# A change to a kernel

A Trainium2 kernel in raw Bass. Each change is traced through the code before it is run; then its result is given, and at the end why.

## The inputs

The reference program's inputs, by name, type and shape:

~~~text
x: float32 [4, 1024, 256]
ctx_768: float32 [4, 64, 192]
L0_xattn_Wq: float32 [256, 256]
L0_xattn_bq: float32 [256]
L0_xattn_Wk: float32 [192, 256]
L0_xattn_bk: float32 [256]
L0_xattn_Wv: float32 [192, 256]
L0_xattn_bv: float32 [256]
L0_ffn_Wg: float32 [8, 256]
L0_ffn_W1: float32 [8, 256, 1024]
L0_ffn_b1: float32 [8, 1024]
L0_ffn_W2: float32 [8, 1024, 256]
L0_ffn_b2: float32 [8, 256]
~~~

## The kernel

This version passes the check below. Parts that the changes do not touch are left out, as marked.

~~~python
from contextlib import ExitStack
import concourse.bass as bass
from concourse import mybir
P = 128
F32 = mybir.dt.float32
F32R = mybir.dt.float32r
BF16 = mybir.dt.bfloat16
I32 = mybir.dt.int32
ALU = mybir.AluOpType
ACT = mybir.ActivationFunctionType
AX = mybir.AxisListType
EPS = 1e-5
ROUNDER = 12582912.0
TOP_K = 2
CAP_RATIO = 1.05
def upto(value):
    return max(value, 0) if isinstance(value, int) else value
def xattn_moe(nc, x, ctx, Wq, bq, Wk, bk, Wv, bv, Wg, W1, b1, W2, b2, out):
    B, S, D = x.shape
    T = B * S
    KEYS, CD = ctx.shape[1:]
    E, _, H = W1.shape
    C = int(round(TOP_K * T * CAP_RATIO / E))
    TILES = T // P
    PAIRS = TILES // 2
    PB = PAIRS // B
    KD = D // P
    HC = H // P
    CR = CD - P
    ST = -(-C // P)
    UT = 3
    UE = ST // UT
    LAST = (C - (ST - 1) * P + 1) // 2 * 2
    SLOTS = ST * P
    UNITS = E * UE
    BODY = 2 * UE
    ROW = D + E
    NT = E * ST
    KG = KEYS + E
    CH = 8
    EARLY = TILES - CH
    assert TILES == 4 * CH
    CHOICES = TOP_K * E
    assert KD == 2 and PB == 4 and ST % UT == 0 and UE == 3 and KEYS == 64 and P < CD <= 2 * P and TILES % 2 == 0
    with ExitStack() as stack:
        def sb(name, shape, dt=F32):
            return stack.enter_context(nc.sbuf_tensor(name, shape, dt))
        def sem(name):
            return stack.enter_context(nc.semaphore(name))
        rows_dram = nc.dram_tensor("rows_scratch", (T + P, ROW), F32).ap()
        bank = [stack.enter_context(nc.psum_tensor(f"bank{i}", [P, 512], F32)) for i in range(8)]
        ps_xT, ps_score, ps_pT, ps_att = bank[0], bank[1], bank[2], bank[3:5]
        ps_prefix, ps_total, ps_table = bank[5], bank[6], bank[7]
        ps_up, ps_turn, ps_y = bank[0:3], bank[3:5], bank[5:8]
        ident = sb("ident", [P, P])
        zeros = sb("zeros", [P, ROW])
# ... lines 57 to 59 left out
        unit_token = sb("unit_token", [P, BODY, UT], I32)
        w1_raw = sb("w1_raw", [P, KD, H])
        w2_raw = sb("w2_raw", [P, HC, D])
        w1_hi = [sb(f"w1_hi{i}", [P, KD, H], F32R) for i in range(2)]
        w1_lo = [sb(f"w1_lo{i}", [P, KD, H], F32R) for i in range(2)]
        w2_hi = [sb(f"w2_hi{i}", [P, HC, D], F32R) for i in range(2)]
        w2_lo = [sb(f"w2_lo{i}", [P, HC, D], F32R) for i in range(2)]
        b2_wide = sb("b2_wide", [P, 2, D])
        gathered = sb("gathered", [P, 3, UT, ROW])
        early = ExitStack()
        def tmp(name, shape, dt=F32):
            return early.enter_context(nc.sbuf_tensor(name, shape, dt))
# ... lines 72 to 77 left out
        before = tmp("before", [P, P], BF16)
# ... lines 79 to 134 left out
        same = tmp("same", [P, TILES, E])
# ... lines 136 to 143 left out
        over = tmp("over", [P, TOP_K, TILES])
# ... lines 145 to 156 left out
        gate_of = sb("gate_of", [P, 3, UT])
        in_hi = [sb(f"in_hi{i}", [P, KD, UT * P], F32R) for i in range(2)]
        in_lo = [sb(f"in_lo{i}", [P, KD, UT * P], F32R) for i in range(2)]
        h_f32 = sb("h_f32", [P, 3, UT * P])
        h_hi = [sb(f"h_hi{i}", [P, HC, UT * P], F32R) for i in range(2)]
        h_lo = [sb(f"h_lo{i}", [P, HC, UT * P], F32R) for i in range(2)]
        y_sum = sb("y_sum", [P, UT, D])
        y_out = sb("y_out", [P, UT, D])
        ctx_in, wk_in, wq_in, wv_in = sem("ctx_in"), sem("wk_in"), sem("wq_in"), sem("wv_in")
        bq_in, b1_in, wg_in = sem("bq_in"), sem("b1_in"), sem("wg_in")
        consts = sem("consts")
# ... lines 168 to 173 left out
        wvT_copied, vg_copied, values_zeroed, values_made = sem("wvT_copied"), sem("vg_copied"), sem("values_zeroed"), sem("values_made")
        pool_waits, act_waits, dve_waits, pe_waits = sem("pool_waits"), sem("act_waits"), sem("dve_waits"), sem("pe_waits")
        x_in = [sem(f"x_in{i}") for i in range(4)]
        xT_made, xT_copied, scores_made, scores_read = sem("xT_made"), sem("xT_copied"), sem("scores_made"), sem("scores_read")
# ... lines 178 to 194 left out
        w1_in, w2_in = sem("w1_in"), sem("w2_in")
        b2_in = [sem("b2_in0"), sem("b2_in1")]
        w1_hi_made, w1_lo_made, w2_hi_made, w2_lo_made = sem("w1_hi_made"), sem("w1_lo_made"), sem("w2_hi_made"), sem("w2_lo_made")
        rows_in = [sem(f"rows_in{i}") for i in range(3)]
        unit_token_made, gate_copied = sem("unit_token_made"), sem("gate_copied")
        turned, in_hi_made, in_lo_made = sem("turned"), sem("in_hi_made"), sem("in_lo_made")
        up_made, gelu_made, h_hi_made, h_lo_made = sem("up_made"), sem("gelu_made"), sem("h_hi_made"), sem("h_lo_made")
        down_made, y_summed, y_ready, y_added = sem("down_made"), sem("y_summed"), sem("y_ready"), sem("y_added")
        x_pairs = x.rearrange("b s d -> (b s) d").rearrange("(n t p) d -> n p t d", t=2, p=P)
        out_pairs = out[0:T, :].rearrange("(n t p) d -> n p t d", t=2, p=P)
        rows_batches = rows_dram[0:T, :].rearrange("(n t p) d -> n p t d", t=4, p=P)
        w1_view = W1.rearrange("e (k p) h -> e p k h", p=P)
        w2_view = W2.rearrange("e (c p) d -> e p c d", p=P)
        def one(view, i):
            if isinstance(i, int):
                return view[i]
            names = "abc"[:len(view.shape) - 1]
            return view[bass.ds(i, 1)].rearrange(f"o {' '.join(names)} -> (o {names[0]}) {' '.join(names[1:])}")
        def cols(ap, start, size):
            return ap[:, start:start + size] if isinstance(start, int) else ap[:, bass.ds(start, size)]
        def steps_of_part1(eng, step):
            for s in range(PB):
                step(0, s, [s - lag >= 0 for lag in range(5)])
            with eng.Fori(1, PAIRS // PB) as it:
                for j in range(PB):
                    step(it, j, [True] * 5)
            for s in range(PAIRS, PAIRS + PB):
                step(PAIRS // PB, s - PAIRS, [s - lag < PAIRS for lag in range(5)])
        def gates_due(it, j):
            return j % 2 == 1 and not (isinstance(it, int) and it == 0)
        def gate_batch(it, j):
            return 2 * it + (j - 3) // 2
        def steps_of_part3(eng, step):
            with eng.Fori(0, UNITS // BODY - 1) as it:
                for u in range(BODY):
                    step(it, u, False)
            for u in range(BODY):
                step(UNITS // BODY - 1, u, True)
        def scan_rows(buf):
            at = CHOICES * EARLY
            return ((buf[:, 0:at].rearrange("p (m t) -> p m t", m=CHOICES), EARLY),
                    (buf[:, at:at + CHOICES * (CH + 1)].rearrange("p (m t) -> p m t", m=CHOICES), CH + 1))
        def count_cols(ps, late):
            at = CHOICES * EARLY
            return ps[:, at:at + CHOICES * CH] if late else ps[:, 0:at]
        def tile_rows(u, j):
            return LAST if u % UE == UE - 1 and j == UT - 1 else P
        def unit_cols(u):
            return (UT - 1) * P + tile_rows(u, UT - 1)
# ... lines 244 to 248 left out
        def _(sp):
            def load_x(pair, ring):
                sp.dma_start(x_sb[:, ring, :, 0:D], one(x_pairs, pair)).then_inc(x_in[ring], 16)
            sp.dma_start(ctx_sb[:], ctx.rearrange("b k c -> (b k) c").rearrange("(n p) c -> p n c", p=P)).then_inc(ctx_in, 16)
            sp.dma_start(wk_sb[:, 0, 0:D], Wk[0:P, :]).then_inc(wk_in, 16)
            sp.dma_start(wk_sb[0:CR, 1, 0:D], Wk[P:CD, :]).then_inc(wk_in, 16)
            sp.dma_start(wq_sb[:], Wq.rearrange("(k p) h -> p k h", p=P)).then_inc(wq_in, 16)
            with nc.allow_non_contiguous_dma(reason="two columns of 128 biases"):
                sp.dma_start(bk_sb[:], bk.rearrange("(k p) -> p k", p=P)).then_inc(wk_in, 16)
                sp.dma_start(bq_sb[:], bq.rearrange("(k p) -> p k", p=P)).then_inc(bq_in, 16)
                sp.dma_start(bv_col[:], bv.rearrange("(k p) -> p k", p=P)).then_inc(wv_in, 16)
            sp.dma_start(wg_sb[:], Wg).then_inc(wg_in, 16)
            sp.dma_start(b1_sb[:], b1.rearrange("e (c p) -> (e c) p", p=P)).then_inc(b1_in, 16)
            load_x(0, 0)
            sp.dma_start(wv_sb[:, 0, 0:D], Wv[0:P, :]).then_inc(wv_in, 16)
            sp.dma_start(wv_sb[0:CR, 1, 0:D], Wv[P:CD, :]).then_inc(wv_in, 16)
            sp.dma_start(bv_sb[:, 0:D], bv.rearrange("(o d) -> o d", o=1).to_broadcast([P, D])).then_inc(wv_in, 16)
            sp.wait_ge(zeroed, 1)
            quarter = P // 4
            for i, stored in enumerate(x1_stored + rows_stored):
                sp.dma_start(rows_dram[T + i * quarter:T + (i + 1) * quarter, :], zeros[0:quarter, :]).then_inc(stored, 16)
            def load_w1(e):
                sp.dma_start(w1_raw[:], one(w1_view, e)).then_inc(w1_in, 16)
            def load_w2(e):
                sp.dma_start(w2_raw[:], one(w2_view, e)).then_inc(w2_in, 16)
            def load_b2(e, ring):
                sp.dma_start(b2_wide[:, ring], (b2[e:e + 1] if isinstance(e, int) else b2[bass.ds(e, 1)]).to_broadcast([P, D])).then_inc(b2_in[ring], 16)
            def step1(it, j, on):
                pair = 4 * it + j
                if on[0] and not (isinstance(it, int) and pair == 0):
                    sp.wait_ge(x1_made, upto(pair - 3))
                    load_x(pair, j)
                if on[4]:
                    sp.wait_ge(x1_made, pair - 3)
                    sp.dma_start(one(out_pairs, pair - 4), x1[:, j % 2, :, 0:D]).then_inc(x1_stored[j % 2], 16)
                if isinstance(it, int) and it == 0 and j == 3:
                    load_w1(0)
                    load_w2(0)
                    load_b2(0, 0)
            steps_of_part1(sp, step1)
            def step3(it, u, last):
                e = 2 * it + u // UE
                if last and u >= UE:
                    return
                if u % UE == 0:
                    sp.wait_ge(w1_hi_made, 4 * e + 4)
                    sp.wait_ge(w1_lo_made, 4 * e + 4)
                    load_w1(e + 1)
                    sp.wait_ge(w2_hi_made, 4 * e + 4)
                    sp.wait_ge(w2_lo_made, 4 * e + 4)
                    load_w2(e + 1)
                    sp.wait_ge(y_summed, UT * UE * e + 1)
                    load_b2(e + 1, (u // UE + 1) % 2)
            steps_of_part3(sp, step3)
            sp.wait_ge(y_added, 16 * (UT * UNITS + 1))
        @block.gpsimd
        def _(pool):
            n = 0
            def const(ins):
                nonlocal n
                n += 1
                ins.then_inc(consts, 1)
            small = dict(allow_small_or_imprecise_dtypes=True)
            pool.sem_inc(rows0_made, 1)
            pool.wait_ge(zeroed, 2)
            pool.dma_start(out[T:T + P, :], zeros[:, 0:D]).then_inc(y_added, 16)
            const(pool.affine_select(out=ident[:], in_=ones[:], compare_op=ALU.is_equal, fill=0.0, base=0, pattern=[[-1, P]], channel_multiplier=1))
            const(pool.memset(minus_half[:], -0.5))
            const(pool.iota(iota_slot[:], [[1, P], [0, CH]], base=0, channel_multiplier=0, **small))
# ... lines 318 to 333 left out
            def step1(it, j, on):
# ... lines 335 to 343 left out
                if on[3]:
# ... lines 345 to 348 left out
                    pool.tensor_scalar(var2[:, r], mv2[:, r, :, 1], 1.0, EPS, ALU.mult, ALU.add)
                    pool.tensor_scalar(nmean2[:, r], mv2[:, r, :, 0], -1.0, 0.0, ALU.mult, ALU.add).then_inc(var2_made, 1)
                    pool.wait_ge(var2_made, pair - 2)
                    pool.tensor_tensor(rstd2[:, r], var2[:, r], minus_half[:], ALU.pow).then_inc(rstd2_made, 1)
                    pool.wait_ge(rstd2_made, pair - 2)
                    pool.tensor_tensor(shift2[:, r], nmean2[:, r], rstd2[:, r], ALU.mult).then_inc(shift2_made, 1)
                    pool.wait_ge(shift2_made, pair - 2)
                    pool.wait_ge(rows_stored[ring // 2], 16 * (it + (j - 3) // 4 + 1))
                    pool.sem_inc(pool_waits, 1)
                    pool.tensor_scalar(rows[:, ring, 0], x1[:, r, 0], rstd2[:, r, 0:1], shift2[:, r, 0:1], ALU.mult, ALU.add).then_inc(rows0_made, 1)
            steps_of_part1(pool, step1)
            def w1_low(e, par):
                w1h, w1l, raw = (a[:].rearrange("p k (b h) -> p (k b) h", b=2) for a in (w1_hi[par], w1_lo[par], w1_raw))
                for b in range(4):
                    pool.wait_ge(w1_hi_made, 4 * e + b + 1)
                    pool.tensor_tensor(w1l[:, b], raw[:, b], w1h[:, b].bitcast(F32), ALU.subtract).then_inc(w1_lo_made, 1)
            def w2_low(e, par):
                w2h, w2l, raw = (a[:].rearrange("p (b c) d -> p b (c d)", b=4) for a in (w2_hi[par], w2_lo[par], w2_raw))
                for b in range(4):
                    pool.wait_ge(w2_hi_made, 4 * e + b + 1)
                    pool.tensor_tensor(w2l[:, b], raw[:, b], w2h[:, b].bitcast(F32), ALU.subtract).then_inc(w2_lo_made, 1)
            pool.wait_ge(w1_in, 16)
            w1_low(0, 0)
            pool.wait_ge(w2_in, 16)
            w2_low(0, 0)
            def gather(it, u):
                ring, index = u % 3, u % BODY
                unit = BODY * it + u
                pool.tensor_copy(unit_token[:, index], cols(slot_token, UT * unit, UT)).then_inc(unit_token_made, 1)
                pool.wait_ge(unit_token_made, unit + 1)
                pool.sem_inc(pool_waits, 1)
                for j in range(UT):
                    n_rows = tile_rows(u, j)
                    pool.indirect_dma_start(
                        gathered[0:n_rows, ring, j, :], None, rows_dram[:, :],
                        bass.IndirectOffsetOnAxis(ap=unit_token[0:n_rows, index, j:j + 1], axis=0),
                    ).then_inc(rows_in[ring], 16)
            for ring in range(2):
                pool.wait_ge(rows_stored[ring], 16 * (PAIRS // 4 + 1))
            for ring in range(2):
                pool.wait_ge(x1_stored[ring], 16 * (PAIRS // 2 + 1))
            pool.wait_ge(slots_ready, 1)
            for u in range(3):
                gather(0, u)
            def step3(it, u, last):
                unit = BODY * it + u
                e = 2 * it + u // UE
                par = (u // UE + 1) % 2
                if not last or u + 3 < BODY:
                    pool.wait_ge(turned, unit + 1)
                    pool.wait_ge(gate_copied, unit + 1)
                    gather(it, u + 3)
                if not last or u < UE:
                    if u % UE == 0:
                        w1_low(e + 1, par)
                    if u % UE == 1:
                        w2_low(e + 1, par)
                for j in range(UT):
                    n_rows, tile = tile_rows(u, j), UT * unit + j
                    pool.wait_ge(y_ready, tile + 2)
                    pool.wait_ge(y_added, 16 * (tile + 1))
                    pool.sem_inc(pool_waits, 1)
                    pool.indirect_dma_start(
                        out[:, :], bass.IndirectOffsetOnAxis(ap=unit_token[0:n_rows, u, j:j + 1], axis=0),
                        y_out[0:n_rows, j, :], None, compute_op=ALU.add,
                    ).then_inc(y_added, 16)
            steps_of_part3(pool, step3)
        @block.scalar
        def _(act):
            act.sem_inc(rows1_made, 1)
            act.wait_ge(ctxT_copied, 2)
            for n, part in ((0, P), (1, CR)):
                act.copy(ctxT_twice[0:part, n], ctxT[0:part, n, :].rearrange("p (b o k) -> p b o k", b=B, o=1).to_broadcast([part, B, 2, KEYS])).then_inc(ctxT_doubled, 1)
            def w1_high(e, par, b):
                w1h, raw = (a[:].rearrange("p k (b h) -> p (k b) h", b=2) for a in (w1_hi[par], w1_raw))
                act.copy(w1h[:, b], raw[:, b]).then_inc(w1_hi_made, 1)
            def w2_high(e, par, b):
                w2h, raw = (a[:].rearrange("p (b c) d -> p b (c d)", b=4) for a in (w2_hi[par], w2_raw))
                act.copy(w2h[:, b], raw[:, b]).then_inc(w2_hi_made, 1)
            def token_rows(chunk):
                for k in range(TOP_K):
                    act.wait_ge(tile_hot_made, 2 * chunk + k + 1)
                    act.wait_ge(hot_free, 2 * chunk + k + 1)
                    act.activation(tokens_hot[:, k, 0], tile_hot[:, k], ACT.Copy, scale=row1[:]).then_inc(token_rows_made, 1)
# ... lines 433 to 481 left out
            def input_high(it, u):
                unit, N = BODY * it + u, unit_cols(u)
                for k in range(KD):
                    act.wait_ge(turned, unit + 1)
                    act.wait_ge(up_made, upto(HC * (unit - 1) + 1))
                    act.copy(in_hi[u % 2][:, k, 0:N], ps_turn[k][:, 0:N]).then_inc(in_hi_made, 1)
            def gelu(it, u, c):
                unit, N = BODY * it + u, unit_cols(u)
                e, chunk = 2 * it + u // UE, HC * u + c
                n = HC * unit + c
                act.wait_ge(up_made, n + 2)
                act.wait_ge(h_lo_made, upto(n - 2))
                act.sem_inc(act_waits, 1)
                act.activation(h_f32[:, chunk % 3, 0:N], ps_up[chunk % 3][:, 0:N], ACT.Gelu, bias=cols(b1T, HC * e + c, 1)).then_inc(gelu_made, 1)
            act.wait_ge(small_copied, 3)
            input_high(0, 0)
            for c in range(HC):
                if c == HC // 2:
                    input_high(0, 1)
                gelu(0, 0, c)
            def step3(it, u, last):
                unit = BODY * it + u
                e, par = 2 * it + u // UE, (u // UE + 1) % 2
                for c in range(HC):
                    if not last or u + 1 < BODY:
                        gelu(it, u + 1, c)
                    if c % 2 == 1 and (not last or u < UE):
                        if u % UE == 0:
                            act.wait_ge(w1_in, 16 * (e + 2))
                            act.wait_ge(up_made, HC * unit + 1)
                            w1_high(e + 1, par, c // 2)
                        if u % UE == 1:
                            act.wait_ge(w2_in, 16 * (e + 2))
                            act.wait_ge(down_made, upto(UT * (unit - 1) + 1))
                            w2_high(e + 1, par, c // 2)
                if not last or u + 2 < BODY:
                    input_high(it, u + 2)
            steps_of_part3(act, step3)
        @block.vector
        def _(dve):
            for begun in (y_summed, y_ready):
                dve.sem_inc(begun, 1)
            dve.memset(zeros[:], 0.0).then_inc(zeroed, 1)
            dve.memset(ones[:], 1.0).then_inc(zeroed, 1)
            dve.memset(mean_w[:], 1.0 / D).then_inc(zeroed, 1)
# ... lines 527 to 564 left out
            def value_gates():
                dve.wait_ge(prep_pe, 9)
                dve.tensor_copy(wv_sb[:, 0, D:ROW], bank[4][:, 0:E]).then_inc(vg_copied, 1)
                dve.tensor_copy(wv_sb[0:CR, 1, D:ROW], bank[4][0:CR, E:2 * E]).then_inc(vg_copied, 1)
                dve.tensor_copy(bv_sb[:, D:ROW], bank[4][:, 2 * E:3 * E]).then_inc(vg_copied, 1)
            def values(b):
                dve.wait_ge(prep_pe, 10 + b)
                dve.wait_ge(vg_copied, 3)
                dve.wait_ge(values_zeroed, 1)
                for t in range(2):
                    half = slice(t * KEYS, (t + 1) * KEYS)
                    dve.tensor_tensor(v_sb[half, b, t], bank[5 + b % 3][half, 0:ROW], bv_sb[half], ALU.add).then_inc(values_made, 1)
            n = 0
            def then(ins, meanwhile=lambda: None):
                nonlocal n
                n += 1
                ins.then_inc(route, 1)
                meanwhile()
                dve.wait_ge(route, n)
            def choose(k, t0, t1, meanwhile=lambda step: None):
                def wide(ap):
                    return ap.rearrange("p (t o) -> p t o", o=1).to_broadcast([P, t1 - t0, E])
# ... lines 587 to 595 left out
            def slots(t0, t1, meanwhile=lambda step: None):
                late = t0 > 0
                total, prefix = count_cols(ps_total, late), count_cols(ps_prefix, late)
                (run, n_run), (keep, _) = scan_rows(running)[late], scan_rows(scan_keep)[late]
                dve.wait_ge(counts_made, late + 1)
                if late:
                    dve.tensor_copy(late_total[:, :, 0], scan_rows(running)[0][0][:, :, EARLY - 1])
                    then(dve.tensor_copy(late_total[:, :, 1:], total.rearrange("p (m t) -> p m t", m=CHOICES)))
                    total = late_total[:].rearrange("p m t -> p (m t)")
                then(dve.tensor_tensor_scan(run.rearrange("p m t -> p (m t)"), keep.rearrange("p m t -> p (m t)"), total, 0.0, ALU.mult, ALU.add), lambda: meanwhile(0))
                then(dve.tensor_tensor(place[:, :, t0:t1], run[:, :, n_run - (t1 - t0):], prefix.rearrange("p (m t) -> p m t", m=CHOICES), ALU.add), lambda: meanwhile(1))
                for k in range(TOP_K):
                    ins = dve.tensor_tensor(picked[:, k * E:(k + 1) * E, t0:t1], place[:, k * E:(k + 1) * E, t0:t1], hot[:, k, t0:t1].rearrange("p t e -> p e t"), ALU.mult)
                then(ins, lambda: meanwhile(2))
                for k in range(TOP_K):
                    ins = dve.tensor_reduce(count[:, k, t0:t1], picked[:, k * E:(k + 1) * E, t0:t1].rearrange("p e t -> p t e"), AX.X, ALU.add)
                then(ins)
                cut = slice(t0, t1)
                dve.tensor_scalar(over[:, :, cut], count[:, :, cut], float(C), 4.0 * NT, ALU.is_ge, ALU.mult)
                dve.scalar_tensor_tensor(out=slot[:, 0, cut], in0=choice[:, 0, cut], scalar=float(SLOTS), in1=count[:, 0, cut], op0=ALU.mult, op1=ALU.add)
                then(dve.scalar_tensor_tensor(out=slot[:, 1, cut], in0=choice[:, 1, cut], scalar=float(SLOTS), in1=count[:, 1, cut], op0=ALU.mult, op1=ALU.subtract))
                dve.tensor_scalar(slot[:, 0, cut], slot[:, 0, cut], float(SLOTS * E), None, ALU.add)
                then(dve.tensor_scalar(slot[:, 1, cut], slot[:, 1, cut], float(SLOTS * E + C - 1), None, ALU.add))
                then(dve.tensor_scalar(tile_f[:, :, cut], slot[:, :, cut], -(P - 1) / 2.0, 1.0 / P, ALU.add, ALU.mult))
                then(dve.tensor_scalar(tile_f[:, :, cut], tile_f[:, :, cut], ROUNDER, -ROUNDER, ALU.add, ALU.add))
                dve.scalar_tensor_tensor(out=slot_lo[:, :, cut], in0=tile_f[:, :, cut], scalar=-float(P), in1=slot[:, :, cut], op0=ALU.mult, op1=ALU.add)
                then(dve.tensor_tensor(tile_of[:, :, cut], tile_f[:, :, cut], over[:, :, cut], ALU.add))
            def of_chunk(row, chunk, size):
                return row[:, CH * chunk:CH * (chunk + 1)].rearrange("p (o n) -> p o n", o=1).to_broadcast([P, size, CH])
            def tile_ones(chunk, k):
                dve.wait_ge(hot_free, 2 * chunk + k + 1)
                dve.tensor_tensor(tile_hot[:, k], iota_tile[:], of_chunk(tile_of[:, k], chunk, NT), ALU.is_equal).then_inc(tile_hot_made, 1)
            def slot_ones(chunk, k):
                dve.tensor_tensor(slot_hot[:, k], iota_slot[:], of_chunk(slot_lo[:, k], chunk, P), ALU.is_equal)
            def tile_numbers(chunk, k):
                dve.wait_ge(tile_hot_made, 2 * chunk + k + 1)
                dve.tensor_tensor(tokens_hot[:, k, 1], tile_hot[:, k], of_chunk(tile_no, chunk, NT), ALU.mult).then_inc(hot_made, 1)
            def one_hots(chunk, k):
                tile_ones(chunk, k)
                slot_ones(chunk, k)
                tile_numbers(chunk, k)
# ... lines 637 to 738 left out
            slots(EARLY, TILES, lambda step: (tile_ones, slot_ones, tile_numbers)[step](2, 1))
            for k in range(TOP_K):
                one_hots(3, k)
            dve.wait_ge(table_made, 1)
            then(dve.tensor_copy(table[:].rearrange("p k a c -> p (k a c)"), ps_table[:, 0:4 * NT]))
            then(dve.scalar_tensor_tensor(out=table0[:], in0=table[:, :, 1], scalar=float(P), in1=table[:, :, 0], op0=ALU.mult, op1=ALU.add))
            then(dve.scalar_tensor_tensor(out=table1[:], in0=table0[:, 0], scalar=0.0, in1=table0[:, 1], op0=ALU.is_equal, op1=ALU.mult))
            then(dve.tensor_tensor(table1[:], table1[:], table0[:, 0], ALU.add))
            then(dve.scalar_tensor_tensor(out=table2[:], in0=table1[:], scalar=0.0, in1=trash[:], op0=ALU.is_equal, op1=ALU.mult))
            dve.scalar_tensor_tensor(out=slot_token[:], in0=table1[:], scalar=-1.0, in1=table2[:], op0=ALU.add, op1=ALU.add).then_inc(slots_ready, 1)
            def input_low(it, u):
                unit, N, ring = BODY * it + u, unit_cols(u), u % 3
                e = 2 * it + u // UE
                for k in range(KD):
                    dve.wait_ge(in_hi_made, KD * unit + k + 1)
                    dve.tensor_tensor(in_lo[u % 2][:, k, 0:N], ps_turn[k][:, 0:N], in_hi[u % 2][:, k, 0:N].bitcast(F32), ALU.subtract).then_inc(in_lo_made, 1)
                gate = gathered[:, ring, :, D + e:D + e + 1] if isinstance(e, int) else gathered[:, ring, :, bass.ds(D + e, 1)]
                dve.wait_ge(y_ready, upto(UT * (unit - 2) + 1))
                dve.tensor_copy(gate_of[:, ring], gate.rearrange("p j o -> p (j o)")).then_inc(gate_copied, 1)
            def hidden_parts(it, u, halfway=None):
                unit, N = BODY * it + u, unit_cols(u)
                dve.wait_ge(down_made, upto(UT * (unit - 1) + 1))
                def low(c):
                    chunk = HC * u + c
                    dve.wait_ge(h_hi_made, HC * unit + c + 1)
                    dve.tensor_tensor(h_lo[u % 2][:, c, 0:N], h_f32[:, chunk % 3, 0:N], h_hi[u % 2][:, c, 0:N].bitcast(F32), ALU.subtract).then_inc(h_lo_made, 1)
                for c in range(HC):
                    chunk = HC * u + c
                    if halfway and c == HC // 2:
                        halfway()
                    dve.wait_ge(gelu_made, HC * unit + c + 1)
                    dve.tensor_copy(h_hi[u % 2][:, c, 0:N], h_f32[:, chunk % 3, 0:N]).then_inc(h_hi_made, 1)
                    if c:
                        low(c - 1)
                low(HC - 1)
            input_low(0, 0)
            hidden_parts(0, 0, halfway=lambda: input_low(0, 1))
            def step3(it, u, last):
                unit, par = BODY * it + u, (u // UE) % 2
                if not last or u + 1 < BODY:
                    hidden_parts(it, u + 1)
                if not last or u + 2 < BODY:
                    input_low(it, u + 2)
                if u % UE == 0:
                    dve.wait_ge(b2_in[par], 16 * (it + 1))
                dve.wait_ge(y_added, 16 * (UT * unit + 1))
                for j in range(UT):
                    m, tile = tile_rows(u, j), UT * unit + j
                    dve.wait_ge(down_made, tile + 2)
                    dve.tensor_tensor(y_sum[0:m, j], ps_y[j][0:m, 0:D], b2_wide[0:m, par], ALU.add).then_inc(y_summed, 1)
                    dve.wait_ge(y_summed, tile + 2)
                    dve.tensor_scalar(y_out[0:m, j], y_sum[0:m, j], gate_of[0:m, u % 3, j:j + 1], None, ALU.mult).then_inc(y_ready, 1)
            steps_of_part3(dve, step3)
        @block.tensor
        def _(pe):
# ... lines 794 to 839 left out
            def value_gates():
                pe.wait_ge(wvT_copied, 1)
                pe.wait_ge(bv_wide_made, KD)
                for h in range(KD):
                    pe.matmul(bank[4][:, 0:E], wvT[:, h, 0:P], wgT[:, h, :], start=(h == 0), stop=(h == KD - 1))
                for h in range(KD):
                    pe.matmul(bank[4][0:CR, E:2 * E], wvT[:, h, P:CD], wgT[:, h, :], start=(h == 0), stop=(h == KD - 1))
                for h in range(KD):
                    ins = pe.matmul(bank[4][:, 2 * E:3 * E], bv_wide[:, h, :], wgT[:, h, :], start=(h == 0), stop=(h == KD - 1))
                ins.then_inc(prep_pe, 1)
# ... lines 850 to 907 left out
            def counts(t0, t1):
                late = t0 > 0
                pe.wait_ge(route, routed[late])
                for k in range(TOP_K):
                    half = slice(k * E * (t1 - t0), (k + 1) * E * (t1 - t0))
                    moving = hot[:, k, t0:t1].rearrange("p t e -> p e t")
                    pe.matmul(count_cols(ps_total, late)[:, half], ones_bf[:], moving, start=True, stop=True)
                    ins = pe.matmul(count_cols(ps_prefix, late)[:, half], before[:], moving, start=True, stop=True)
                ins.then_inc(counts_made, 1)
            def add_to_table(chunk, k):
                tokens = tokens_hot[:, k].rearrange("p a c n -> p n (a c)")
                pe.wait_ge(hot_made, 2 * chunk + k + 1)
                pe.wait_ge(token_rows_made, 2 * chunk + k + 1)
                for n in range(CH):
                    ins = pe.matmul(ps_table[:, 2 * k * NT:2 * (k + 1) * NT], slot_hot[:, k, :, n], tokens[:, n], start=False, stop=False, skip_group_check=True)
                ins.then_inc(hot_free, 1)
# ... lines 924 to 930 left out
            for chunk in range(2, TILES // CH):
                for k in range(TOP_K):
                    add_to_table(chunk, k)
            pe.matmul(ps_table[:, 0:4 * NT], zeros_bf[:, 0:P], zeros_bf[:], start=False, stop=True, skip_group_check=True).then_inc(table_made, 1)
            def turn(it, u):
                unit, ring = BODY * it + u, u % 3
                pe.wait_ge(rows_in[ring], 16 * UT * (2 * it + u // 3 + 1))
                pe.wait_ge(in_lo_made, KD * unit)
                for k in range(KD):
                    for j in range(UT):
                        m = tile_rows(u, j)
                        ins = pe.transpose(ps_turn[k][:, j * P:j * P + m], gathered[0:m, ring, j, k * P:(k + 1) * P], ident[0:m, 0:m])
                ins.then_inc(turned, 1)
            def up(it, u, halfway=None):
                unit, N, e, par = BODY * it + u, unit_cols(u), 2 * it + u // UE, (u // UE) % 2
                if u % UE == 0:
                    pe.wait_ge(w1_hi_made, 4 * e + 4)
                    pe.wait_ge(w1_lo_made, 4 * e + 4)
                for c in range(HC):
                    chunk, cut = HC * u + c, slice(c * P, (c + 1) * P)
                    to = ps_up[chunk % 3][:, 0:N]
                    if halfway and c == HC // 2:
                        halfway()
                    pe.wait_ge(gelu_made, upto(HC * unit + c - 2))
                    for k in range(KD):
                        hi, lo = in_hi[u % 2][:, k, 0:N], in_lo[u % 2][:, k, 0:N]
                        if c == 0:
                            pe.wait_ge(in_hi_made, KD * unit + k + 1)
                        pe.matmul(to, w1_hi[par][:, k, cut], hi, start=(k == 0), stop=False)
                        pe.matmul(to, w1_lo[par][:, k, cut], hi, start=False, stop=False)
                        if c == 0:
                            pe.wait_ge(in_lo_made, KD * unit + k + 1)
                        ins = pe.matmul(to, w1_hi[par][:, k, cut], lo, start=False, stop=(k == KD - 1))
                    ins.then_inc(up_made, 1)
            def down(it, u):
                unit, e, par = BODY * it + u, 2 * it + u // UE, (u // UE) % 2
                pe.wait_ge(y_summed, UT * unit + 1)
                if u % UE == 0:
                    pe.wait_ge(w2_hi_made, 4 * e + 4)
                    pe.wait_ge(w2_lo_made, 4 * e + 4)
                for j in range(UT):
                    m = tile_rows(u, j)
                    to = ps_y[j][0:m, 0:D]
                    for c in range(HC):
                        if j == 0:
                            pe.wait_ge(h_lo_made, HC * unit + c + 1)
                        hi, lo = (h[u % 2][:, c, j * P:j * P + m] for h in (h_hi, h_lo))
                        pe.matmul(to, hi, w2_hi[par][:, c, :], start=(c == 0), stop=False)
                        pe.matmul(to, hi, w2_lo[par][:, c, :], start=False, stop=False)
                        ins = pe.matmul(to, lo, w2_hi[par][:, c, :], start=False, stop=(c == HC - 1))
                    ins.then_inc(down_made, 1)
            turn(0, 0)
            up(0, 0, halfway=lambda: turn(0, 1))
            def step3(it, u, last):
                if not last or u + 1 < BODY:
                    up(it, u + 1)
                if not last or u + 2 < BODY:
                    turn(it, u + 2)
                down(it, u)
            steps_of_part3(pe, step3)
_INS = ["x", "ctx_768", "L0_xattn_Wq", "L0_xattn_bq", "L0_xattn_Wk", "L0_xattn_bk", "L0_xattn_Wv", "L0_xattn_bv",
        "L0_ffn_Wg", "L0_ffn_W1", "L0_ffn_b1", "L0_ffn_W2", "L0_ffn_b2"]
def kernel(**inputs):
# ... lines 994 to 999 left out
    for name in _INS:
        a = _np.ascontiguousarray(inputs[name])
        arrays[f"in_{name}_dram"] = a
        args.append(nc.dram_tensor(f"in_{name}_dram", a.shape, _mybir.dt.from_np(a.dtype), kind="ExternalInput").ap())
    B, S, D = inputs["x"].shape
    args.append(nc.dram_tensor("out_0_dram", (B * S + P, D), _mybir.dt.float32, kind="ExternalOutput").ap())
# ... lines 1006 to 1009 left out
~~~

## The check

Each version is built for the chip and then run in the instruction-level simulator with its race detector on. The run must end, and the outputs must be finite and agree with the reference within bounds. A version can fail by a data race, a semaphore race, a deadlock, NaN or inf, wrong values, a read of memory that it has not written, or a refusal by the build. The simulator fills memory that was never written with NaN and refuses most reads of bytes that still belong to an earlier tile. The race detector takes semaphore waits and drains, with what follows from them, as order. Queue order serves between TensorE's matmuls and transposes, except in the row-tile case below; on another engine it does not order a compute instruction's write after an earlier compute instruction's read, whatever the distance. It also counts as data races, when nothing orders them, two engines on one PSUM bank and 32-partition quadrant, reads included; two matmuls from different row tiles of one tiling mode into one bank and quadrant; and two Pool instructions in which different Q7 cores both read or both write the same 16 partitions, the cores being counted from each operand's start partition. A wait on an engine's compute instruction covers its earlier compute instructions. Most reads of SBUF or PSUM bytes last written under another tensor's name are refused, padding included.

## Change 1, to the kernel above

~~~diff
--- before.py
+++ after.py
@@ -297,10 +297,10 @@
                     sp.wait_ge(w2_hi_made, 4 * e + 4)
                     sp.wait_ge(w2_lo_made, 4 * e + 4)
                     load_w2(e + 1)
-                    sp.wait_ge(y_summed, UT * UE * e + 1)
+                    sp.wait_ge(y_summed, UT * UE * e + UT)
                     load_b2(e + 1, (u // UE + 1) % 2)
             steps_of_part3(sp, step3)
-            sp.wait_ge(y_added, 16 * (UT * UNITS + 1))
+            sp.wait_ge(y_added, 16 * (UT * UNITS + UT))
         @block.gpsimd
         def _(pool):
             n = 0
@@ -311,7 +311,8 @@
             small = dict(allow_small_or_imprecise_dtypes=True)
             pool.sem_inc(rows0_made, 1)
             pool.wait_ge(zeroed, 2)
-            pool.dma_start(out[T:T + P, :], zeros[:, 0:D]).then_inc(y_added, 16)
+            for start, stop in ((0, 48), (48, 96), (96, P)):
+                pool.dma_start(out[T + start:T + stop, :], zeros[start:stop, 0:D]).then_inc(y_added, 16)
             const(pool.affine_select(out=ident[:], in_=ones[:], compare_op=ALU.is_equal, fill=0.0, base=0, pattern=[[-1, P]], channel_multiplier=1))
             const(pool.memset(minus_half[:], -0.5))
             const(pool.iota(iota_slot[:], [[1, P], [0, CH]], base=0, channel_multiplier=0, **small))
@@ -357,56 +358,40 @@
                     pool.sem_inc(pool_waits, 1)
                     pool.tensor_scalar(rows[:, ring, 0], x1[:, r, 0], rstd2[:, r, 0:1], shift2[:, r, 0:1], ALU.mult, ALU.add).then_inc(rows0_made, 1)
             steps_of_part1(pool, step1)
-            def w1_low(e, par):
-                w1h, w1l, raw = (a[:].rearrange("p k (b h) -> p (k b) h", b=2) for a in (w1_hi[par], w1_lo[par], w1_raw))
-                for b in range(4):
-                    pool.wait_ge(w1_hi_made, 4 * e + b + 1)
-                    pool.tensor_tensor(w1l[:, b], raw[:, b], w1h[:, b].bitcast(F32), ALU.subtract).then_inc(w1_lo_made, 1)
-            def w2_low(e, par):
-                w2h, w2l, raw = (a[:].rearrange("p (b c) d -> p b (c d)", b=4) for a in (w2_hi[par], w2_lo[par], w2_raw))
-                for b in range(4):
-                    pool.wait_ge(w2_hi_made, 4 * e + b + 1)
-                    pool.tensor_tensor(w2l[:, b], raw[:, b], w2h[:, b].bitcast(F32), ALU.subtract).then_inc(w2_lo_made, 1)
-            pool.wait_ge(w1_in, 16)
-            w1_low(0, 0)
-            pool.wait_ge(w2_in, 16)
-            w2_low(0, 0)
-            def gather(it, u):
-                ring, index = u % 3, u % BODY
-                unit = BODY * it + u
+            def unit_tokens(it, u):
+                unit, index = BODY * it + u, u % BODY
                 pool.tensor_copy(unit_token[:, index], cols(slot_token, UT * unit, UT)).then_inc(unit_token_made, 1)
-                pool.wait_ge(unit_token_made, unit + 1)
-                pool.sem_inc(pool_waits, 1)
-                for j in range(UT):
-                    n_rows = tile_rows(u, j)
-                    pool.indirect_dma_start(
-                        gathered[0:n_rows, ring, j, :], None, rows_dram[:, :],
-                        bass.IndirectOffsetOnAxis(ap=unit_token[0:n_rows, index, j:j + 1], axis=0),
-                    ).then_inc(rows_in[ring], 16)
+            def gather(it, u, j):
+                ring, index, n_rows = u % 3, u % BODY, tile_rows(u, j)
+                if j == 0:
+                    pool.wait_ge(unit_token_made, BODY * it + u + 1)
+                    pool.sem_inc(pool_waits, 1)
+                pool.indirect_dma_start(
+                    gathered[0:n_rows, ring, j, :], None, rows_dram[:, :],
+                    bass.IndirectOffsetOnAxis(ap=unit_token[0:n_rows, index, j:j + 1], axis=0),
+                ).then_inc(rows_in[ring], 16)
             for ring in range(2):
                 pool.wait_ge(rows_stored[ring], 16 * (PAIRS // 4 + 1))
             for ring in range(2):
                 pool.wait_ge(x1_stored[ring], 16 * (PAIRS // 2 + 1))
             pool.wait_ge(slots_ready, 1)
             for u in range(3):
-                gather(0, u)
+                unit_tokens(0, u)
+                for j in range(UT):
+                    gather(0, u, j)
             def step3(it, u, last):
                 unit = BODY * it + u
-                e = 2 * it + u // UE
-                par = (u // UE + 1) % 2
-                if not last or u + 3 < BODY:
+                more = not last or u + 3 < BODY
+                if more:
                     pool.wait_ge(turned, unit + 1)
                     pool.wait_ge(gate_copied, unit + 1)
-                    gather(it, u + 3)
-                if not last or u < UE:
-                    if u % UE == 0:
-                        w1_low(e + 1, par)
-                    if u % UE == 1:
-                        w2_low(e + 1, par)
+                    unit_tokens(it, u + 3)
                 for j in range(UT):
+                    if more:
+                        gather(it, u + 3, j)
                     n_rows, tile = tile_rows(u, j), UT * unit + j
-                    pool.wait_ge(y_ready, tile + 2)
-                    pool.wait_ge(y_added, 16 * (tile + 1))
+                    pool.wait_ge(y_ready, tile + UT + 1)
+                    pool.wait_ge(y_added, 16 * (tile + UT))
                     pool.sem_inc(pool_waits, 1)
                     pool.indirect_dma_start(
                         out[:, :], bass.IndirectOffsetOnAxis(ap=unit_token[0:n_rows, u, j:j + 1], axis=0),
@@ -499,6 +484,12 @@
                 if c == HC // 2:
                     input_high(0, 1)
                 gelu(0, 0, c)
+            def scale(it, u, j):
+                unit, m = BODY * it + u, tile_rows(u, j)
+                act.wait_ge(y_added, 16 * (UT * unit + j + 1))
+                act.wait_ge(y_summed, UT * (unit + 1) + j + 1)
+                act.sem_inc(act_waits, 1)
+                act.activation(y_out[0:m, j], y_sum[0:m, j], ACT.Copy, scale=gate_of[0:m, u % 3, j:j + 1]).then_inc(y_ready, 1)
             def step3(it, u, last):
                 unit = BODY * it + u
                 e, par = 2 * it + u // UE, (u // UE + 1) % 2
@@ -514,13 +505,18 @@
                             act.wait_ge(w2_in, 16 * (e + 2))
                             act.wait_ge(down_made, upto(UT * (unit - 1) + 1))
                             w2_high(e + 1, par, c // 2)
-                if not last or u + 2 < BODY:
-                    input_high(it, u + 2)
+                    if c == 4:
+                        scale(it, u, 0)
+                    if c == 5 and (not last or u + 2 < BODY):
+                        input_high(it, u + 2)
+                    if c == 7:
+                        scale(it, u, 1)
+                scale(it, u, 2)
             steps_of_part3(act, step3)
         @block.vector
         def _(dve):
             for begun in (y_summed, y_ready):
-                dve.sem_inc(begun, 1)
+                dve.sem_inc(begun, UT)
             dve.memset(zeros[:], 0.0).then_inc(zeroed, 1)
             dve.memset(ones[:], 1.0).then_inc(zeroed, 1)
             dve.memset(mean_w[:], 1.0 / D).then_inc(zeroed, 1)
@@ -739,6 +735,16 @@
             slots(EARLY, TILES, lambda step: (tile_ones, slot_ones, tile_numbers)[step](2, 1))
             for k in range(TOP_K):
                 one_hots(3, k)
+            def w1_low(e, par, b):
+                w1h, w1l, raw = (a[:].rearrange("p k (b h) -> p (k b) h", b=2) for a in (w1_hi[par], w1_lo[par], w1_raw))
+                dve.wait_ge(w1_hi_made, 4 * e + b + 1)
+                dve.tensor_tensor(w1l[:, b], raw[:, b], w1h[:, b].bitcast(F32), ALU.subtract).then_inc(w1_lo_made, 1)
+            def w2_low(e, par, b):
+                w2h, w2l, raw = (a[:].rearrange("p (b c) d -> p b (c d)", b=4) for a in (w2_hi[par], w2_lo[par], w2_raw))
+                dve.wait_ge(w2_hi_made, 4 * e + b + 1)
+                dve.tensor_tensor(w2l[:, b], raw[:, b], w2h[:, b].bitcast(F32), ALU.subtract).then_inc(w2_lo_made, 1)
+            for b in range(4):
+                w1_low(0, 0, b)
             dve.wait_ge(table_made, 1)
             then(dve.tensor_copy(table[:].rearrange("p k a c -> p (k a c)"), ps_table[:, 0:4 * NT]))
             then(dve.scalar_tensor_tensor(out=table0[:], in0=table[:, :, 1], scalar=float(P), in1=table[:, :, 0], op0=ALU.mult, op1=ALU.add))
@@ -746,6 +752,8 @@
             then(dve.tensor_tensor(table1[:], table1[:], table0[:, 0], ALU.add))
             then(dve.scalar_tensor_tensor(out=table2[:], in0=table1[:], scalar=0.0, in1=trash[:], op0=ALU.is_equal, op1=ALU.mult))
             dve.scalar_tensor_tensor(out=slot_token[:], in0=table1[:], scalar=-1.0, in1=table2[:], op0=ALU.add, op1=ALU.add).then_inc(slots_ready, 1)
+            for b in range(4):
+                w2_low(0, 0, b)
             def input_low(it, u):
                 unit, N, ring = BODY * it + u, unit_cols(u), u % 3
                 e = 2 * it + u // UE
@@ -755,39 +763,54 @@
                 gate = gathered[:, ring, :, D + e:D + e + 1] if isinstance(e, int) else gathered[:, ring, :, bass.ds(D + e, 1)]
                 dve.wait_ge(y_ready, upto(UT * (unit - 2) + 1))
                 dve.tensor_copy(gate_of[:, ring], gate.rearrange("p j o -> p (j o)")).then_inc(gate_copied, 1)
-            def hidden_parts(it, u, halfway=None):
-                unit, N = BODY * it + u, unit_cols(u)
-                dve.wait_ge(down_made, upto(UT * (unit - 1) + 1))
-                def low(c):
-                    chunk = HC * u + c
-                    dve.wait_ge(h_hi_made, HC * unit + c + 1)
-                    dve.tensor_tensor(h_lo[u % 2][:, c, 0:N], h_f32[:, chunk % 3, 0:N], h_hi[u % 2][:, c, 0:N].bitcast(F32), ALU.subtract).then_inc(h_lo_made, 1)
+            def hidden_high(it, u, c):
+                unit, N, chunk = BODY * it + u, unit_cols(u), HC * u + c
+                dve.wait_ge(gelu_made, HC * unit + c + 1)
+                dve.tensor_copy(h_hi[u % 2][:, c, 0:N], h_f32[:, chunk % 3, 0:N]).then_inc(h_hi_made, 1)
+            def hidden_low(it, u, c):
+                unit, N, chunk = BODY * it + u, unit_cols(u), HC * u + c
+                dve.wait_ge(h_hi_made, HC * unit + c + 1)
+                dve.tensor_tensor(h_lo[u % 2][:, c, 0:N], h_f32[:, chunk % 3, 0:N], h_hi[u % 2][:, c, 0:N].bitcast(F32), ALU.subtract).then_inc(h_lo_made, 1)
+            def add_bias(it, u, j):
+                unit, par, m = BODY * it + u, (u // UE) % 2, tile_rows(u, j)
+                tile = UT * unit + j
+                if u % UE == 0 and j == 0:
+                    dve.wait_ge(b2_in[par], 16 * (it + 1))
+                dve.wait_ge(down_made, tile + 2)
+                dve.wait_ge(y_ready, tile + 1)
+                dve.tensor_tensor(y_sum[0:m, j], ps_y[j][0:m, 0:D], b2_wide[0:m, par], ALU.add).then_inc(y_summed, 1)
+            input_low(0, 0)
+            for c in range(HC):
+                if c == HC // 2:
+                    input_low(0, 1)
+                hidden_high(0, 0, c)
+                if c:
+                    hidden_low(0, 0, c - 1)
+            hidden_low(0, 0, HC - 1)
+            def step3(it, u, last):
+                unit, e, par = BODY * it + u, 2 * it + u // UE, (u // UE + 1) % 2
+                more = not last or u + 1 < BODY
+                if more:
+                    dve.wait_ge(down_made, upto(UT * unit + 1))
                 for c in range(HC):
-                    chunk = HC * u + c
-                    if halfway and c == HC // 2:
-                        halfway()
-                    dve.wait_ge(gelu_made, HC * unit + c + 1)
-                    dve.tensor_copy(h_hi[u % 2][:, c, 0:N], h_f32[:, chunk % 3, 0:N]).then_inc(h_hi_made, 1)
-                    if c:
-                        low(c - 1)
-                low(HC - 1)
-            input_low(0, 0)
-            hidden_parts(0, 0, halfway=lambda: input_low(0, 1))
-            def step3(it, u, last):
-                unit, par = BODY * it + u, (u // UE) % 2
-                if not last or u + 1 < BODY:
-                    hidden_parts(it, u + 1)
-                if not last or u + 2 < BODY:
-                    input_low(it, u + 2)
-                if u % UE == 0:
-                    dve.wait_ge(b2_in[par], 16 * (it + 1))
-                dve.wait_ge(y_added, 16 * (UT * unit + 1))
-                for j in range(UT):
-                    m, tile = tile_rows(u, j), UT * unit + j
-                    dve.wait_ge(down_made, tile + 2)
-                    dve.tensor_tensor(y_sum[0:m, j], ps_y[j][0:m, 0:D], b2_wide[0:m, par], ALU.add).then_inc(y_summed, 1)
-                    dve.wait_ge(y_summed, tile + 2)
-                    dve.tensor_scalar(y_out[0:m, j], y_sum[0:m, j], gate_of[0:m, u % 3, j:j + 1], None, ALU.mult).then_inc(y_ready, 1)
+                    if more:
+                        hidden_high(it, u + 1, c)
+                        if c:
+                            hidden_low(it, u + 1, c - 1)
+                    if c % 2 == 1 and (not last or u < UE):
+                        if u % UE == 0:
+                            w1_low(e + 1, par, c // 2)
+                        if u % UE == 1:
+                            w2_low(e + 1, par, c // 2)
+                    if c == 3:
+                        add_bias(it, u, 0)
+                    if c == 6:
+                        add_bias(it, u, 1)
+                        if not last or u + 2 < BODY:
+                            input_low(it, u + 2)
+                if more:
+                    hidden_low(it, u + 1, HC - 1)
+                add_bias(it, u, 2)
             steps_of_part3(dve, step3)
         @block.tensor
         def _(pe):
@@ -941,52 +964,55 @@
                         m = tile_rows(u, j)
                         ins = pe.transpose(ps_turn[k][:, j * P:j * P + m], gathered[0:m, ring, j, k * P:(k + 1) * P], ident[0:m, 0:m])
                 ins.then_inc(turned, 1)
-            def up(it, u, halfway=None):
+            def up(it, u, c):
                 unit, N, e, par = BODY * it + u, unit_cols(u), 2 * it + u // UE, (u // UE) % 2
-                if u % UE == 0:
+                if u % UE == 0 and c == 0:
                     pe.wait_ge(w1_hi_made, 4 * e + 4)
                     pe.wait_ge(w1_lo_made, 4 * e + 4)
-                for c in range(HC):
-                    chunk, cut = HC * u + c, slice(c * P, (c + 1) * P)
-                    to = ps_up[chunk % 3][:, 0:N]
-                    if halfway and c == HC // 2:
-                        halfway()
-                    pe.wait_ge(gelu_made, upto(HC * unit + c - 2))
-                    for k in range(KD):
-                        hi, lo = in_hi[u % 2][:, k, 0:N], in_lo[u % 2][:, k, 0:N]
-                        if c == 0:
-                            pe.wait_ge(in_hi_made, KD * unit + k + 1)
-                        pe.matmul(to, w1_hi[par][:, k, cut], hi, start=(k == 0), stop=False)
-                        pe.matmul(to, w1_lo[par][:, k, cut], hi, start=False, stop=False)
-                        if c == 0:
-                            pe.wait_ge(in_lo_made, KD * unit + k + 1)
-                        ins = pe.matmul(to, w1_hi[par][:, k, cut], lo, start=False, stop=(k == KD - 1))
-                    ins.then_inc(up_made, 1)
-            def down(it, u):
+                chunk, cut = HC * u + c, slice(c * P, (c + 1) * P)
+                to = ps_up[chunk % 3][:, 0:N]
+                pe.wait_ge(gelu_made, upto(HC * unit + c - 2))
+                for k in range(KD):
+                    hi, lo = in_hi[u % 2][:, k, 0:N], in_lo[u % 2][:, k, 0:N]
+                    if c == 0:
+                        pe.wait_ge(in_hi_made, KD * unit + k + 1)
+                    pe.matmul(to, w1_hi[par][:, k, cut], hi, start=(k == 0), stop=False)
+                    pe.matmul(to, w1_lo[par][:, k, cut], hi, start=False, stop=False)
+                    if c == 0:
+                        pe.wait_ge(in_lo_made, KD * unit + k + 1)
+                    ins = pe.matmul(to, w1_hi[par][:, k, cut], lo, start=False, stop=(k == KD - 1))
+                ins.then_inc(up_made, 1)
+            def down(it, u, part):
                 unit, e, par = BODY * it + u, 2 * it + u // UE, (u // UE) % 2
-                pe.wait_ge(y_summed, UT * unit + 1)
-                if u % UE == 0:
+                if u % UE == 0 and part == 0:
                     pe.wait_ge(w2_hi_made, 4 * e + 4)
                     pe.wait_ge(w2_lo_made, 4 * e + 4)
-                for j in range(UT):
+                for q in range(UT * part, UT * (part + 1)):
+                    j, c = q // HC, q % HC
                     m = tile_rows(u, j)
                     to = ps_y[j][0:m, 0:D]
-                    for c in range(HC):
-                        if j == 0:
-                            pe.wait_ge(h_lo_made, HC * unit + c + 1)
-                        hi, lo = (h[u % 2][:, c, j * P:j * P + m] for h in (h_hi, h_lo))
-                        pe.matmul(to, hi, w2_hi[par][:, c, :], start=(c == 0), stop=False)
-                        pe.matmul(to, hi, w2_lo[par][:, c, :], start=False, stop=False)
-                        ins = pe.matmul(to, lo, w2_hi[par][:, c, :], start=False, stop=(c == HC - 1))
-                    ins.then_inc(down_made, 1)
+                    if c == 0:
+                        pe.wait_ge(y_summed, UT * unit + j + 1)
+                    if j == 0:
+                        pe.wait_ge(h_lo_made, HC * unit + c + 1)
+                    hi, lo = (h[u % 2][:, c, j * P:j * P + m] for h in (h_hi, h_lo))
+                    pe.matmul(to, hi, w2_hi[par][:, c, :], start=(c == 0), stop=False)
+                    pe.matmul(to, hi, w2_lo[par][:, c, :], start=False, stop=False)
+                    ins = pe.matmul(to, lo, w2_hi[par][:, c, :], start=False, stop=(c == HC - 1))
+                    if c == HC - 1:
+                        ins.then_inc(down_made, 1)
             turn(0, 0)
-            up(0, 0, halfway=lambda: turn(0, 1))
+            for c in range(HC):
+                if c == HC // 2:
+                    turn(0, 1)
+                up(0, 0, c)
             def step3(it, u, last):
-                if not last or u + 1 < BODY:
-                    up(it, u + 1)
-                if not last or u + 2 < BODY:
-                    turn(it, u + 2)
-                down(it, u)
+                for c in range(HC):
+                    if not last or u + 1 < BODY:
+                        up(it, u + 1, c)
+                    if c == HC // 2 and (not last or u + 2 < BODY):
+                        turn(it, u + 2)
+                    down(it, u, c)
             steps_of_part3(pe, step3)
 _INS = ["x", "ctx_768", "L0_xattn_Wq", "L0_xattn_bq", "L0_xattn_Wk", "L0_xattn_bk", "L0_xattn_Wv", "L0_xattn_bv",
         "L0_ffn_Wg", "L0_ffn_W1", "L0_ffn_b1", "L0_ffn_W2", "L0_ffn_b2"]
~~~

### Trace

1. The hunks, in order.
- SP: the `load_b2` wait becomes `UT * UE * e + UT`, and the final `y_added` wait becomes `16 * (UT * UNITS + UT)`.
- Pool: the one zero DMA into `out[T:T + P]` becomes three, all on `y_added`.
- Pool: `w1_low` and `w2_low` leave. `gather` splits into `unit_tokens` and per-tile gathers interleaved with scatters, and the scatter waits shift to `tile + UT + 1` and `16 * (tile + UT)`.
- ACT: new `scale` writes `y_out` and increments `y_ready`; `input_high` moves to c == 5.
- DVE: initial increments of `y_summed` and `y_ready` become 3. `w1_low`/`w2_low` arrive, `hidden_parts` is split, `add_bias` is new, and the `y_out` multiply leaves.
- PE: `up` and `down` are cut into HC parts and interleaved; `turn` sits at c == HC // 2.

2. Shapes. `scale` at c == 7 and `w1_low` with `c // 2` covering 0..3 give HC = 8. `down` part p covers q = 3p..3p+2, so parts 0..7 cover q = 0..23 = 3 tiles × 8 chunks. Tile 0 ends at q = 7 (part 2), tile 1 at q = 15 (part 5), tile 2 at q = 23 (part 7). Each tile's `down_made` increment falls on c == HC - 1, so the count per unit stays 3.

3. SP counts. `y_summed` starts at 3. At expert e the wait 9e + 3 means 9e sums are done, so expert e-1's reads of the `b2_wide` ring are finished. The final `y_added` total is 3 + 3·UNITS DMAs, which equals the constant. Both close.

4. PE against DVE on `ps_y`. `down` waits `y_summed` ≥ 3·unit + j + 1, that is, sums through tile-3, the previous reader of that bank. `add_bias` waits `down_made` ≥ tile + 2; `down_made` carries an offset of one that is set in left-out lines, consistent with the unchanged `upto(UT * (unit - 1) + 1)`. It also waits `y_ready` ≥ tile + 1: offset 3 gives scales through tile-3, which guards `y_sum`. Closed.

5. Can a cycle form? In step u, PE does up(u+1,0), down 0, up 1, down 1, up 2, down 2. DVE at c = 3 runs `hidden_high(u+1,3)`, which needs gelu 3, which needs up 3, which PE issues after down 2; then `add_bias` 0 follows. ACT reaches `scale` 0 after gelu 4, which needs h_lo through chunk 1; DVE has made chunk 2 by c = 3. `turn(u+2)` at c = 4 needs gathers from Pool step u-1; the third of those follows the scatter of (u-1,1), which needs the scale at c = 7 of step u-1, already earlier in ACT's queue. DVE's `add_bias` 1 at c = 6 needs down part 5, and up 5 needs only gelu 2. In the last trip `more` is false: only down, `add_bias` and `scale` run in a chain. No cycle is found.

6. The unchanged gate wait: `dve.wait_ge(y_ready, upto(UT * (unit - 2) + 1))`. With the offset now 3, does it still cover all reads of `gate_of`? In step u, input_low(u+2) overwrites ring (u-1) % 3. The wait is 3u + 1, which is only 3u - 2 scales, so tile (u-1,2) is not covered by it; `add_bias` 1 raises it to 3u + 2, still one short. However, input_low first waits `in_hi_made` for unit u+2, which ACT increments at c = 5 of step u, after `scale(u-1, 2)` in its queue. A wait on an engine's compute instruction covers its earlier compute instructions, so this ordering survives.

7. Moved weight subtractions. DVE waits `w1_hi_made`. ACT made those after `w1_in` and after `up_made` ≥ 8·unit + 1, so PE's reads of `w1_lo[par]` by expert e-1 are done. For w2, ACT waits `down_made` ≥ 3(unit-1) + 1, covering the last unit of expert e-1. SP reloads the raw buffers only after both `_lo_made` counts. The initial `w1_high(0, ...)` calls are in left-out lines. Operands start at partition 0 and are legal for VectorE.

8. Pool gathers. `unit_tokens(u+3)` overwrites an index last used by unit u-3; the scatter waits of step u-1 have already shown those scatters complete. `gathered` ring reuse waits `turned` and `gate_copied`. `turn` waits the full 48 per ring. Closed.

9. `scale` as an instruction: ACT.Copy with a [m,1] SBUF scale, as in `token_rows`; `gate_of` and `y_sum` are ordered by `y_summed` from DVE. `y_ready` is incremented by DVE once and then by ACT, but ACT's first comes after `y_summed` ≥ 4, later than DVE's start increment, so those are ordered.

10. `y_added` at the start. Pool issues three DMAs, rows 0-48, 48-96 and 96-128, each `.then_inc(y_added, 16)`, with no wait between them. Who waits on partial values? `act.wait_ge(y_added, 16 * (UT * unit + j + 1))`: for unit 0 these are 16, 32 and 48. Pool's first wait is `16 * (0 + UT)` = 48, but only after `y_ready` ≥ 4, which needs `scale(0, 0)`, so it comes after ACT's wait for 16. Does anything else order the three DMAs before ACT's wait? Pool's later gathers come after their issue, not after their completion; no printed line waits on `y_added` earlier.

11. So the wait for 16 meets three DMAs in flight on one semaphore. The Trainium skill's DMA page says each DMA runs on up to 16 engines that finish independently, that two DMAs sharing a semaphore can fill a count together, and that DMAs on one queue are not ordered in completion. The wait for 16 can therefore be met by increments of any of the three, likewise 32. Only 48 is unambiguous. The old code had one DMA of 16 and a first wait of 16, so this is new.

12. Is it harmless? At unit 0 `y_out` has no earlier scatter reader, so no byte is endangered, and the trash rows are protected by Pool's 48. The check, though, also counts a wait that different increments can meet, regardless of bytes. From tile 3 on, waits are 16·(tile + 1) and Pool serialises scatters (each waits 16·(tile + 3), all earlier ones), so those waits are unambiguous.

13. Weighing: buffers, banks, counts and queue order trace clean, the gate wait closing through `in_hi_made`. The one open fault is the pair of ACT waits for 16 and 32 against three unordered zeroing DMAs, present on every schedule because nothing orders the completions. The remaining doubt is whether the detector takes same-queue DMA increments as ordered. The expected outcome is a semaphore race on `y_added` at `scale(0, 0)`.

Verdict before the run: it fails with a semaphore race (chance of passing: 34 in 100).

### Result

The version passed the check. It also gave the right result on a Trainium2 chip.

## Why change 1 passed

A near version failed with a data race:

~~~text
RaceCondition: Single-core race (core 0)
READ(out_0_dram) without proper synchronization with prior op WRITE(out_0_dram) that updates y_added1 to 32, but this READ only waited on y_added1 >= 16. Both are SDMA packets (numbered per (queue, engine) ring, over the whole run, in the order their producers registered them): prior is packet #20 on SWDGE queue 0 (qPoolDynamic) engine 10; current is packet #21 on SWDGE queue 0 (qPoolDynamic) engine 10: same ring (engine 10), but no packet from #20 up to (not including) #21 carries DMB, and a bit on the later packet itself orders nothing before it. Remedy: DMB on the earlier packet (or one bet [cut]
[cut]
~~~

From that version to this one (the hunks that bear on the fault; 3 others are left out):

~~~diff
--- before.py
+++ after.py
@@ -200,6 +200,5 @@
         turned, in_hi_made, in_lo_made = sem("turned"), sem("in_hi_made"), sem("in_lo_made")
         up_made, gelu_made, h_hi_made, h_lo_made = sem("up_made"), sem("gelu_made"), sem("h_hi_made"), sem("h_lo_made")
-        down_made, y_summed, y_ready = sem("down_made"), sem("y_summed"), sem("y_ready")
-        y_added = [sem(f"y_added{i}") for i in range(2)]
+        down_made, y_summed, y_ready, y_added = sem("down_made"), sem("y_summed"), sem("y_ready"), sem("y_added")
         x_pairs = x.rearrange("b s d -> (b s) d").rearrange("(n t p) d -> n p t d", t=2, p=P)
         out_pairs = out[0:T, :].rearrange("(n t p) d -> n p t d", t=2, p=P)
@@ -314,7 +312,6 @@
             pool.sem_inc(rows0_made, 1)
             pool.wait_ge(zeroed, 2)
-            for r, added in enumerate(y_added):
-                half = slice(r * P // 2, (r + 1) * P // 2)
-                pool.dma_start(out[T + r * P // 2:T + (r + 1) * P // 2, :], zeros[half, 0:D]).then_inc(added, 16)
+            for start, stop in ((0, 48), (48, 96), (96, P)):
+                pool.dma_start(out[T + start:T + stop, :], zeros[start:stop, 0:D]).then_inc(y_added, 16)
             const(pool.affine_select(out=ident[:], in_=ones[:], compare_op=ALU.is_equal, fill=0.0, base=0, pattern=[[-1, P]], channel_multiplier=1))
             const(pool.memset(minus_half[:], -0.5))
@@ -380,22 +377,25 @@
             pool.wait_ge(slots_ready, 1)
             for u in range(3):
-                gather(0, u)
+                unit_tokens(0, u)
+                for j in range(UT):
+                    gather(0, u, j)
             def step3(it, u, last):
                 unit = BODY * it + u
-                if not last or u + 3 < BODY:
+                more = not last or u + 3 < BODY
+                if more:
                     pool.wait_ge(turned, unit + 1)
                     pool.wait_ge(gate_copied, unit + 1)
-                    gather(it, u + 3)
-                if u % UE == 0:
-                    for r, added in enumerate(y_added):
-                        pool.wait_ge(added, 16 + 16 * UT * (UE * it + (u + 1 - r) // 2))
+                    unit_tokens(it, u + 3)
                 for j in range(UT):
+                    if more:
+                        gather(it, u + 3, j)
                     n_rows, tile = tile_rows(u, j), UT * unit + j
                     pool.wait_ge(y_ready, tile + UT + 1)
+                    pool.wait_ge(y_added, 16 * (tile + UT))
                     pool.sem_inc(pool_waits, 1)
                     pool.indirect_dma_start(
                         out[:, :], bass.IndirectOffsetOnAxis(ap=unit_token[0:n_rows, u, j:j + 1], axis=0),
-                        y_out[0:n_rows, u % 2, j, :], None, compute_op=ALU.add,
-                    ).then_inc(y_added[u % 2], 16)
+                        y_out[0:n_rows, j, :], None, compute_op=ALU.add,
+                    ).then_inc(y_added, 16)
             steps_of_part3(pool, step3)
         @block.scalar
@@ -487,9 +487,8 @@
             def scale(it, u, j):
                 unit, m = BODY * it + u, tile_rows(u, j)
-                if j == 0:
-                    act.wait_ge(y_added[u % 2], 16 + 16 * UT * (UE * it + u // 2))
+                act.wait_ge(y_added, 16 * (UT * unit + j + 1))
                 act.wait_ge(y_summed, UT * (unit + 1) + j + 1)
                 act.sem_inc(act_waits, 1)
-                act.activation(y_out[0:m, u % 2, j], y_sum[0:m, j], ACT.Copy, scale=gate_of[0:m, u % 3, j:j + 1]).then_inc(y_ready, 1)
+                act.activation(y_out[0:m, j], y_sum[0:m, j], ACT.Copy, scale=gate_of[0:m, u % 3, j:j + 1]).then_inc(y_ready, 1)
             def step3(it, u, last):
                 unit = BODY * it + u
~~~

The easiest place to break is the accumulating scatter into `out`. Each one reads its destination and writes it later, and the Trainium skill's DMA page says that only a semaphore wait protects those bytes from an earlier accumulate.

Here every scatter first runs `pool.wait_ge(y_added, 16 * (tile + UT))`. Three zeroing DMAs and `tile` earlier scatters supply exactly 16·(tile + 3), so all earlier writes have landed. For tile 4 the wait is 112: 48 plus four scatters.

In the near version Pool waited on `y_added` only under `if u % UE == 0:`, then issued scatters with only `y_ready` waits between them. Its message says a READ of `out_0_dram` waited on `y_added1 >= 16`, while the prior WRITE takes that semaphore to 32. The pair is likely the first two scatters of unit 1. Both packets were in one ring, and that did not order them.

The early ACT waits for 16 and 32 are also safe by the DMA page. On SWDGE all 16 engines post the increment, and a semaphore increment lands only after every earlier write from that engine. Full `rows_in[0]` = 48 therefore follows the zeroing increments, and `scale(0, 0)` follows it through `turn(0, 0)`. That the detector uses this path is likely; the message does not show it.

The trace in hindsight. Step 10 went wrong: "Pool's later gathers come after their issue, not after their completion; no printed line waits on `y_added` earlier." It looked only for a wait on `y_added` and ignored what the gathers' own increments imply. Step 11 cited the warning about two DMAs in flight on one semaphore, without checking that they were still in flight when ACT waits.

The printed chain was `gather(0, u, j)` with `.then_inc(rows_in[ring], 16)`, then `pe.wait_ge(rows_in[ring], 16 * UT * ...)`, `turned`, and on to `scale(0, 0)`. With the strongly ordered increment of the DMA page, `y_added` is already 48 there. Steps 11 and 13 fall with step 10, so the passing version does not have that fault.

Step 12 held the deciding fact, that each scatter waits for all earlier ones, but used it only for semaphore counts. No step tested the read and write of `out` between consecutive scatters. Step 6's gate argument recounts correctly. Step 5 slips where it says that `more` is false in the last trip: on DVE it is false only at that trip's last step, u = 5, while earlier steps still run the `up` and hidden work; its finding of no cycle stands.

To carry over. When accumulating scatters share a destination, check that each waits for the full count of all earlier ones. Before calling a partial wait on several SWDGE DMAs ambiguous, check whether a later SWDGE DMA's completed wait, whose strongly ordered increments follow theirs on all 16 engines, already precedes it.
